# A change to a kernel

A Trainium2 kernel in raw Bass. Each change is traced through the code before it is run; then its result is given, and at the end why.

## The inputs

From the reference program:

~~~python
kernel_name = 'mk_decoder_preln_d2_seqx_r8_1da5e3'
~~~

The reference program's inputs, by name, type and shape:

~~~text
x: float32 [32, 64, 256]
ctx_2048: float32 [32, 64, 256]
L0_attn_wq_codes: float32 [256, 2048]
L0_attn_wq_scales: float32 [8, 2048]
L0_attn_bq: float32 [2048]
L0_attn_wk_codes: float32 [256, 2048]
L0_attn_wk_scales: float32 [8, 2048]
L0_attn_bk: float32 [2048]
L0_attn_wv_codes: float32 [256, 2048]
L0_attn_wv_scales: float32 [8, 2048]
L0_attn_bv: float32 [2048]
L0_attn_wo_codes: float32 [2048, 256]
L0_attn_wo_scales: float32 [64, 256]
L0_attn_bo: float32 [256]
L0_xattn_wq: float32 [256, 2048]
L0_xattn_wk: float32 [256, 512]
L0_xattn_wv: float32 [256, 512]
L0_xattn_wo: float32 [2048, 256]
L0_xattn_wk_ctx: float32 [256, 512]
L0_xattn_wv_ctx: float32 [256, 512]
L0_xattn_q_norm_w: float32 [128]
L0_xattn_k_norm_w: float32 [128]
L0_ffn_w_gate: float32 [256, 1024]
L0_ffn_w_up: float32 [256, 1024]
L0_ffn_w_down: float32 [1024, 256]
L1_attn_Wq: float32 [256, 256]
L1_attn_Wk: float32 [256, 64]
L1_attn_Wv: float32 [256, 64]
L1_attn_Wo: float32 [256, 256]
L1_ffn_gate_weight: float32 [32, 256]
L1_ffn_gate_up_proj: float32 [32, 192, 256]
L1_ffn_down_proj: float32 [32, 256, 96]
L1_ffn_similarity: float32 [32, 32]
~~~

## The kernel

This version passes the check below. Parts that the changes do not touch are left out, as marked.

~~~python
import numpy as np
from contextlib import ExitStack, contextmanager
import concourse.bass as bass
from concourse import mybir
F32 = mybir.dt.float32
F16 = mybir.dt.float16
I32 = mybir.dt.int32
BF16 = mybir.dt.bfloat16
ALU = mybir.AluOpType
ACT = mybir.ActivationFunctionType
AX = mybir.AxisListType
P = 128
B, S, D = 32, 64, 256
# ... lines 14 to 16 left out
SUBS = 4
# ... lines 18 to 22 left out
        self.sem = core.sem(name)
        self.per = per
    def at(self, i, k):
        return i * self.per + (self.per + k)
# ... lines 27 to 55 left out
        self.ps = ctx.enter_context(nc.psum_tensor("ps", [P, 8, 512], F32))
# ... lines 57 to 59 left out
        self.ident = base.take([P, P], F32)
# ... lines 61 to 126 left out
def spread(ap, n):
    return ap.unsqueeze(len(ap.shape)).broadcast_to([*ap.shape, n])
# ... lines 129 to 133 left out
def credit(eng, *tallies):
    for t in tallies:
        eng.sem_inc(t.sem, t.per)
def product(nc, out, stationary, moving, start, stop, group=True):
    pairs = [(a, b) for x, a in enumerate(stationary) for y, b in enumerate(moving) if x + y < 2]
    for n, (a, b) in enumerate(pairs):
        last = nc.tensor.matmul(out, a, b, start=start and n == 0, stop=stop and n == len(pairs) - 1,
                                skip_group_check=not group)
    return last
ATTN_HEADS, ATTN_HD = 16, 128
# ... lines 144 to 167 left out
def attn_stage(core, w, jobs=(), first=0):
    nc, ps = core.nc, core.ps
    Q, K, V, SC, T, O, A = 0, 1, 2, 3, 4, 5, (6, 7)
    region = Region(core, AT_ATTN)
    sb = lambda shape, dt=F32: region.take(shape, dt)
    bias, bo = sb([P, 3, ATTN_HEADS]), sb([P, D])
# ... lines 174 to 179 left out
    top, total, inv = (sb([P, 2, SUBS]) for _ in range(3))
    shift, e = (sb([P, 2, SUBS, S]) for _ in range(2))
    prob = sb([P, 2, SUBS, P])
# ... lines 183 to 185 left out
    sem = lambda name: core.sem("attn_" + name)
# ... lines 187 to 191 left out
    tally = lambda name, per: Tally(core, "attn_" + name, per)
# ... lines 193 to 197 left out
    maxed, shifted, summed, inverse = (tally(c, ATTN_HEADS) for c in ("maxed", "shifted", "summed", "inverse"))
    exped = tally("exped", ATTN_HEADS)
    probs = tally("probs", 2 * ATTN_HEADS)
# ... lines 201 to 204 left out
    o_lo = tally("o_lo", ATTN_HEADS)
    projected = tally("projected", ATTN_HEADS)
    added = tally("added", SUBS)
    raw = w.raw(core)
    with nc.Block() as block:
# ... lines 210 to 304 left out
        def _(act):
# ... lines 306 to 311 left out
            def body(i, alive):
                for t in range(ATTN_HEADS):
# ... lines 314 to 332 left out
                    if alive(h):
# ... lines 334 to 336 left out
                        nc.scalar.activation(oT[0][:, h % 2, :], ps[:, O, :], ACT.Identity, bias=bias[:, 2, hh:hh + 1]).then_inc(o_hi.sem, 1)
            steps(act, body)
        @block.vector
        def _(dve):
# ... lines 341 to 348 left out
            for t in range(TILES + lag):
# ... lines 350 to 353 left out
                if t >= lag:
# ... lines 355 to 357 left out
                    nc.vector.tensor_tensor(x_all[1][part], ps[:, (Q, K, V, SC)[c % ATTN_RING], 0:D].rearrange("p (k q) -> p k q", q=P),
                                            x_all[0][part], ALU.subtract).then_inc(s_lo, 1)
            dve.wait_ge(s_lo, TILES)
            dve.wait_ge(s_small, ATTN_SMALL)
            def body(i, alive):
                for t in range(ATTN_HEADS):
# ... lines 364 to 370 left out
                    if alive(h):
                        dve.wait_ge(scored.sem, scored.at(i, h + 1))
                        nc.vector.tensor_reduce(top[:, h % 2, :], scores[:, h % 2], AX.X, ALU.max).then_inc(maxed.sem, 1)
                        dve.wait_ge(maxed.sem, maxed.at(i, h + 1))
                        dve.wait_ge(exped.sem, exped.at(i, h - 1))
                        nc.vector.tensor_tensor(shift[:, h % 2], scores[:, h % 2], spread(top[:, h % 2, :], S), ALU.subtract).then_inc(shifted.sem, 1)
                        dve.wait_ge(exped.sem, exped.at(i, h + 1))
                        dve.wait_ge(probs.sem, probs.at(i, 2 * h - 2))
                        nc.vector.tensor_reduce(total[:, h % 2, :], e[:, h % 2], AX.X, ALU.add).then_inc(summed.sem, 1)
                        dve.wait_ge(summed.sem, summed.at(i, h + 1))
                        nc.vector.reciprocal(inv[:, h % 2, :], total[:, h % 2, :]).then_inc(inverse.sem, 1)
                    if alive(t):
# ... lines 383 to 385 left out
                        nc.vector.tensor_scalar(kT[:, h % 2, :], ps[:, K, :], bias[:, 1, h:h + 1], None, ALU.add).then_inc(k_kept.sem, 1)
                    h = t - 3
                    if alive(h):
# ... lines 389 to 391 left out
                        nc.vector.scalar_tensor_tensor(out=oT[1][:, h % 2, :], in0=ps[:, O, :], scalar=bias[:, 2, hh:hh + 1], in1=oT[0][:, h % 2, :],
                                                       op0=ALU.add, op1=ALU.subtract).then_inc(o_lo.sem, 1)
                    if alive(t - 4) and t == 3:
                        dve.wait_ge(s_biased, TILES)
                        dve.wait_ge(projected.sem, projected.at(i, 0))
                        for s in range(SUBS):
                            xs = core.x[:, (i - 1) * SUBS + s, :]
                            nc.vector.tensor_tensor(xs, ps[:, A[s // 2], s % 2 * D:(s % 2 + 1) * D], xs, ALU.add).then_inc(added.sem, 1)
                        for s in range(SUBS):
                            dve.wait_ge(added.sem, added.before(i, s + 1))
# ... lines 402 to 404 left out
        def _(pool):
            credit(pool, probs)
            nc.gpsimd.memset(prob[:, :, :, :], 0.0).then_inc(s_cleared, 1)
            pool.wait_ge(s_cleared, 1)
            def make(j):
                src, sc, dst = raw[j]
# ... lines 411 to 414 left out
                nc.gpsimd.tensor_tensor(dst, a, b, ALU.mult).then_inc(s_made, 1)
# ... lines 416 to 420 left out
            for i in range(STEPS + 1):
                alive = (lambda k: k >= 0) if i == 0 else (lambda k: k < 0) if i == STEPS else (lambda k: True)
                for t in range(ATTN_HEADS):
                    h = t - 1
                    if done < len(raw):
                        if alive(h - 1):
                            pool.wait_ge(probs.sem, probs.at(i, 2 * h))
# ... lines 428 to 431 left out
                    if alive(h):
                        pool.wait_ge(inverse.sem, inverse.at(i, h + 1))
                        pool.wait_ge(turned.sem, turned.at(i, h - 1))
                        for b in range(2):
                            r = slice(b * S, (b + 1) * S)
                            nc.gpsimd.tensor_tensor(prob[r, h % 2, :, b * S:(b + 1) * S], e[r, h % 2], spread(inv[r, h % 2, :], S),
                                                    ALU.mult).then_inc(probs.sem, 1)
                    if i == 0:
                        if alive(h):
                            pool.wait_ge(probs.sem, probs.at(i, 2 * h + 2))
# ... lines 442 to 445 left out
                    if 1 <= i < STEPS and later < len(jobs):
                        pool.wait_ge(probs.sem, probs.at(i, 2 * h + 2))
# ... lines 448 to 450 left out
CROSS_HEADS, CROSS_KVH, CROSS_HD = 16, 4, 128
CROSS_REP = CROSS_HEADS // CROSS_KVH
CROSS_GW = CROSS_REP * CROSS_HD
CROSS_SCALE = 1.0 / float(np.sqrt(CROSS_HD))
CROSS_RMS_EPS = 1e-6
CROSS_UNITS = SUBS * CROSS_KVH
CROSS_TURNS = 2 + CROSS_KVH
CROSS_NORMS = 2 * CROSS_KVH + CROSS_HEADS
CROSS_KEYS = 2 * S
class CrossWeights:
    def __init__(self, region):
        self.q = [region.take([P, KD, CROSS_HEADS * CROSS_HD], F16) for p in range(2)]
        self.kv = [region.take([P, 4, KD, CROSS_KVH * CROSS_HD], F16) for p in range(2)]
# ... lines 464 to 474 left out
def cross_stage(core, w, jobs=(), first=0):
    nc, ps = core.nc, core.ps
    QP, KVP, TQ, SC, PT, O, ACC, LNB = range(8)
    tally = lambda name, per: Tally(core, "x_" + name, per)
    xn = tally("xn", SUBS)
    xn_turned = tally("xn_turned", SUBS)
    x_hi = tally("x_hi", SUBS)
    x_lo = tally("x_lo", SUBS)
    c_hi, c_lo = tally("c_hi", SUBS), tally("c_lo", SUBS)
    kv_ready, q_ready = tally("kv_ready", CROSS_UNITS), tally("q_ready", CROSS_UNITS)
    kv_kept, q_kept = tally("kv_kept", CROSS_UNITS), tally("q_kept", CROSS_UNITS)
    squared = tally("squared", SUBS * CROSS_TURNS)
    summed = tally("summed", SUBS * CROSS_TURNS)
# ... lines 488 to 497 stand in the diff
    mixed, o_hi, o_lo = tally("mixed", CROSS_UNITS), tally("o_hi", CROSS_UNITS), tally("o_lo", CROSS_UNITS)
    projected = tally("projected", CROSS_UNITS)
    added = tally("added", SUBS)
    s_ctx = [core.sem("x_ctx0"), core.sem("x_ctx1")]
# ... lines 502 to 504 left out
    with ExitStack() as own:
        def sb(name, shape, dt):
            return region.take(shape, dt)
# ... lines 508 to 510 left out
        root = sb("root", [P, 3, CROSS_NORMS], F32)
        qs = sb("qs", [P, 2, CROSS_KVH, CROSS_GW], F32)
        ks = sb("ks", [P, 2, CROSS_KVH * CROSS_HD], F32)
        cRaw = sb("cRaw", [P, 2, KD, P], F32)
        v = sb("v", [P, SUBS, 2, CROSS_KVH * CROSS_HD], F32)
        square = sb("square", [P, 2, CROSS_GW], F32)
        sums, rms = sb("sums", [P, 2, CROSS_NORMS], F32), sb("rms", [P, 2, CROSS_NORMS], F32)
# ... lines 518 to 532 stand in the diff
            return ([0, 1], [2], [3, 4], [5])[g]
        def unit(t, lag):
            k = t - lag
            return k, k // CROSS_KVH, k % CROSS_KVH
        @block.sync
        def _(sp):
            for n, name in enumerate(("cos", "sin", "L0_xattn_q_norm_w", "L0_xattn_k_norm_w")):
                sp.dma_start(raw[:, n, :], core.ins[name]).then_inc(s_const, 16)
            sp.dma_start(maskf[:, :], core.ins["mask"]).then_inc(s_const, 16)
            stage_weights(core, sp, jobs, first)
        @block.tensor
        def _(pe):
            credit(pe, xn_turned, kv_ready, q_ready, turned, scored, p_turned, mixed, projected)
            def body(i, alive):
                for t in range(CROSS_UNITS):
                    k, s, g = unit(t, L_TURN)
                    if alive(k) and g == 0:
                        pe.wait_ge(xn.sem, xn.at(i, s + 1))
                        pe.wait_ge(x_lo.sem, x_lo.at(i, s))
                        for c in range(KD):
                            last = nc.tensor.transpose(ps[:, LNB, c * P:(c + 1) * P], xnorm[:, s % 2, c * P:(c + 1) * P], core.ident[:, :])
                        last.then_inc(xn_turned.sem, 1)
                    k, s, g = unit(t, L_PROJ)
                    if alive(k):
                        src = cT if g % 2 == 0 else xT
                        if g == 0:
                            pe.wait_ge(c_lo.sem, c_lo.at(i, s + 1))
                            pe.wait_ge(x_lo.sem, x_lo.at(i, s + 1))
# ... lines 561 to 565 left out
                        pe.wait_ge(squared.sem, squared.at(i, CROSS_TURNS * s + min(g, 2) + g))
                        for c in range(KD):
                            last = product(nc, ps[:, QP, :], [q[:, s % 2, c, :] for q in xT], [q[:, c, g * CROSS_GW:(g + 1) * CROSS_GW] for q in w.q], c == 0, c == KD - 1)
                        last.then_inc(q_ready.sem, 1)
                    k, s, g = unit(t, L_SCORE)
# ... lines 571 to 578 stand in the diff
                                last = nc.tensor.matmul(ps[:, SC, c * CROSS_KEYS:(c + 1) * CROSS_KEYS], qT[:, k % 2, b, r * P:(r + 1) * P],
                                                        kT[:, s % 2, g, b, :], start=False, stop=True, skip_group_check=True)
                        last.then_inc(scored.sem, 1)
                    k, s, g = unit(t, L_MIX)
                    if alive(k):
                        pe.wait_ge(pT_kept.sem, pT_kept.at(i, k + 1))
                        pe.wait_ge(o_lo.sem, o_lo.at(i, k))
                        for b in range(2):
                            last = nc.tensor.matmul(ps[:, O, b * CROSS_REP * S:(b + 1) * CROSS_REP * S], v[:, s % SUBS, b, g * CROSS_HD:(g + 1) * CROSS_HD],
# ... lines 588 to 590 left out
                    if alive(k):
                        pe.wait_ge(probs.sem, probs.at(i, k + 1))
                        pe.wait_ge(pT_kept.sem, pT_kept.at(i, k))
                        for c in range(4):
                            last = nc.tensor.transpose(ps[:, PT, c * P:(c + 1) * P], prob[:, k % 2, c, :], core.ident[:, :])
                        last.then_inc(p_turned.sem, 1)
                    k, s, g = unit(t, L_FLIP)
# ... lines 598 to 604 stand in the diff
                            last.then_inc(turned.sem, 1)
                    k, s, g = unit(t, L_OUT)
                    if alive(k):
                        pe.wait_ge(o_lo.sem, o_lo.at(i, k + 1))
                        if g == 0:
                            pe.wait_ge(added.sem, added.at(i, s))
                        for r in range(CROSS_REP):
                            last = product(nc, ps[:, ACC, 0:D], [q[:, k % 2, r, :] for q in oT], [q[:, g * CROSS_REP + r, :] for q in w.out],
                                           g == 0 and r == 0, g == CROSS_KVH - 1 and r == CROSS_REP - 1)
                        last.then_inc(projected.sem, 1)
                    k, s, g = unit(t, L_FLIP)
# ... lines 616 to 622 stand in the diff
                            last.then_inc(turned.sem, 1)
            steps(pe, body)
        @block.scalar
        def _(act):
            credit(act, x_hi, kv_kept, q_kept, squared, turn_kept, exped, pT_kept, o_hi)
            def body(i, alive):
                for t in range(CROSS_UNITS):
                    k, s, g = unit(t, L_TURN)
                    if alive(k) and g == 0:
                        act.wait_ge(xn_turned.sem, xn_turned.at(i, s + 1))
                        act.wait_ge(q_ready.sem, q_ready.at(i, CROSS_KVH * (s - 1)))
                        nc.scalar.activation(xT[0][:, s % 2], ps[:, LNB, 0:D].rearrange("p (c q) -> p c q", c=KD), ACT.Copy).then_inc(x_hi.sem, 1)
                    k, s, g = unit(t, L_PROJ)
                    if alive(k):
                        act.wait_ge(kv_ready.sem, kv_ready.at(i, k + 1))
                        if g < 2:
                            n = CROSS_TURNS * s + 2 * g
                            act.wait_ge(roped.sem, roped.at(i, CROSS_TURNS * (s - 1) + g + 1))
                            nc.scalar.activation(ks[:, g, :], ps[:, KVP, :], ACT.Copy)
                            act.wait_ge(summed.sem, summed.at(i, n - 1))
                            nc.scalar.activation(square[:, n % 2, :], ps[:, KVP, :], ACT.Square, scale=CROSS_SCALE).then_inc(squared.sem, 1)
                            act.wait_ge(squared.sem, squared.at(i, n + 1))
                            act.sem_inc(kv_kept.sem, 1)
                        else:
                            half = g - 2
                            act.wait_ge(mixed.sem, mixed.at(i, CROSS_KVH * (s - 3)))
                            nc.scalar.activation(v[half * S:(half + 1) * S, s % SUBS, 0, :], ps[0:S, KVP, :], ACT.Copy)
                            nc.scalar.activation(v[half * S:(half + 1) * S, s % SUBS, 1, :], ps[S:P, KVP, :], ACT.Copy).then_inc(kv_kept.sem, 1)
                        act.wait_ge(q_ready.sem, q_ready.at(i, k + 1))
                        n = CROSS_TURNS * s + min(g + 1, 2) + g
                        act.wait_ge(roped.sem, roped.at(i, CROSS_TURNS * (s - 2) + g + 3))
                        nc.scalar.activation(qs[:, s % 2, g, :], ps[:, QP, :], ACT.Copy).then_inc(q_kept.sem, 1)
                        act.wait_ge(summed.sem, summed.at(i, n - 1))
# ... lines 656 to 664 stand in the diff
                        act.wait_ge(projected.sem, projected.at(i, k - 1))
                        nc.scalar.activation(oT[0][:, k % 2].rearrange("p r (b q) -> p b r q", b=2),
                                             ps[:, O, :].rearrange("p (b r q) -> p b r q", b=2, r=CROSS_REP), ACT.Copy).then_inc(o_hi.sem, 1)
                    k, s, g = unit(t, L_PTURN)
# ... lines 669 to 673 left out
                    if alive(k):
                        for u in turns_at(g):
                            n = CROSS_TURNS * s + u
                            act.wait_ge(turned.sem, turned.at(i, n + 1))
                            if u < 2:
                                act.wait_ge(scored.sem, scored.at(i, CROSS_KVH * (s - 1)))
                                nc.scalar.activation(kT[:, s % 2, :, :, u * S:(u + 1) * S],
                                                     ps[:, TQ, :].rearrange("p (g b m) -> p g b m", g=CROSS_KVH, b=2), ACT.Copy).then_inc(turn_kept.sem, 1)
                            else:
                                kq = CROSS_KVH * s + u - 2
                                act.wait_ge(scored.sem, scored.at(i, kq - 1))
                                nc.scalar.activation(qT[:, kq % 2].rearrange("p b (r q) -> p r b q", r=CROSS_REP),
                                                     ps[:, TQ, :].rearrange("p (r b q) -> p r b q", r=CROSS_REP, b=2), ACT.Copy).then_inc(turn_kept.sem, 1)
            steps(act, body)
# ... lines 688 to 694 stand in the diff
                for n in range(2):
                    nc.vector.tensor_tensor(table[:, n, 0, :], raw[:, 0, :], raw[:, 2 + n, :], ALU.mult)
# ... lines 697 to 703 stand in the diff
                for t in range(CROSS_UNITS):
                    k, s, g = unit(t, 0)
                    if alive(k) and g == 0:
                        dve.wait_ge(xn_turned.sem, xn_turned.at(i, s - 1))
                        normalise(core, dve, xnorm[:, s % 2, :], i * SUBS + s).then_inc(xn.sem, 1)
# ... lines 709 to 711 left out
                    if alive(k):
                        for u in turns_at(g):
                            n = CROSS_TURNS * s + u
# ... lines 715 to 717 left out
                            dve.wait_ge(joined.sem, joined.at(i, n - 1))
                            a4, b4, s4 = (q.rearrange("p (r d) -> p r d", d=CROSS_HD) for q in (ropeA[:, n % 4, :], ropeB[:, n % 2, :], src))
                            if u == 0:
                                last = nc.vector.tensor_tensor(a4, s4, raw[:, 3, :].unsqueeze(1).broadcast_to([P, CROSS_REP, CROSS_HD]), ALU.mult)
                            else:
                                nc.vector.tensor_tensor(a4, s4, tab[:, 0, :].unsqueeze(1).broadcast_to([P, CROSS_REP, CROSS_HD]), ALU.mult)
                                for a, b in ((0, half), (half, 0)):
                                    last = nc.vector.tensor_tensor(b4[:, :, a:a + half], s4[:, :, b:b + half],
                                                                   tab[:, 1, a:a + half].unsqueeze(1).broadcast_to([P, CROSS_REP, half]), ALU.mult)
                            last.then_inc(roped.sem, 1)
                    k, s, g = unit(t, L_SCORE)
                    if alive(k):
                        sc = ps[:, SC, :].rearrange("p (c m) -> p c m", c=4)
# ... lines 731 to 738 stand in the diff
                        nc.vector.tensor_tensor(xT[1][:, s % 2], ps[:, LNB, 0:D].rearrange("p (c q) -> p c q", c=KD),
                                                xT[0][:, s % 2], ALU.subtract).then_inc(x_lo.sem, 1)
                    k, s, g = unit(t, L_PROJ)
                    if alive(k):
                        for n, row in {0: [(0, 0), (1, 2)], 1: [(2, 1), (3, 3)], 2: [(4, 4)], 3: [(5, 5)]}[g]:
                            dve.wait_ge(squared.sem, squared.at(i, CROSS_TURNS * s + n + 1))
                            if n == 0:
                                dve.wait_ge(rooted.sem, rooted.at(i, RSQRT_STEPS * (s - 1)))
                            nc.vector.tensor_reduce(sums[:, s % 2, row * CROSS_KVH:(row + 1) * CROSS_KVH],
# ... lines 748 to 754 stand in the diff
                        dve.wait_ge(o_hi.sem, o_hi.at(i, k + 1))
                        nc.vector.tensor_tensor(oT[1][:, k % 2].rearrange("p r (b q) -> p b r q", b=2),
                                                ps[:, O, :].rearrange("p (b r q) -> p b r q", b=2, r=CROSS_REP),
                                                oT[0][:, k % 2].rearrange("p r (b q) -> p b r q", b=2), ALU.subtract).then_inc(o_lo.sem, 1)
                    k, s, g = unit(t, L_SCORE)
                    if alive(k):
                        dve.wait_ge(exped.sem, exped.at(i, k + 1))
                        dve.wait_ge(probs.sem, probs.at(i, k - 1))
                        nc.vector.tensor_reduce(total[:, k % 2, :], e[:, k % 2], AX.X, ALU.add).then_inc(totalled.sem, 1)
                        dve.wait_ge(totalled.sem, totalled.at(i, k + 1))
                        nc.vector.reciprocal(inv[:, k % 2, :], total[:, k % 2, :]).then_inc(inverse.sem, 1)
                    k, s, g = unit(t, L_OUT)
                    if alive(k) and g == CROSS_KVH - 1:
                        dve.wait_ge(projected.sem, projected.at(i, k + 1))
                        tile = core.x[:, i * SUBS + s, :]
                        nc.vector.tensor_tensor(tile, ps[:, ACC, 0:D], tile, ALU.add).then_inc(added.sem, 1)
                        dve.wait_ge(added.sem, added.at(i, s + 1))
                        measure(core, dve, i * SUBS + s)
# ... lines 773 to 779 stand in the diff
            load_context(0)
            load_context(1)
            for i in range(STEPS + 1):
                alive = (lambda k: k >= 0) if i == 0 else (lambda k: k < 0) if i == STEPS else (lambda k: True)
                for t in range(CROSS_UNITS):
                    k, s, g = unit(t, L_ROPE)
                    if alive(k):
                        if g == 0:
                            pool.wait_ge(rooted.sem, rooted.at(i, RSQRT_STEPS * (s + 1)))
                        for u in turns_at(g):
                            n = CROSS_TURNS * s + u
                            pool.wait_ge(roped.sem, roped.at(i, n + 1))
                            a = ropeA[:, n % 4, :]
                            if u > 0:
                                nc.gpsimd.tensor_tensor(a, a, ropeB[:, n % 2, :], ALU.add).then_inc(joined.sem, 1)
# ... lines 795 to 802 stand in the diff
                        pool.wait_ge(p_turned.sem, p_turned.at(i, k - 1))
                        nc.gpsimd.tensor_tensor(prob[:, k % 2], e[:, k % 2], spread(inv[:, k % 2, :], CROSS_KEYS), ALU.mult).then_inc(probs.sem, 1)
                    k, s, g = unit(t, 0)
                    if alive(k) and g == 0:
# ... lines 807 to 809 left out
                        pool.wait_ge(kv_ready.sem, kv_ready.at(i, CROSS_KVH * (s - 1)))
                        pool.sem_inc(core.passed, 1)
                        nc.gpsimd.tensor_copy(cT[0][:, s % 2], src).then_inc(c_hi.sem, 1)
                        pool.wait_ge(c_hi.sem, c_hi.at(i, s + 1))
                        nc.gpsimd.tensor_tensor(cT[1][:, s % 2], src, cT[0][:, s % 2], ALU.subtract).then_inc(c_lo.sem, 1)
                        if tile + 2 < TILES:
                            pool.wait_ge(c_lo.sem, c_lo.at(i, s + 1))
                            load_context(tile + 2)
                    if i < STEPS:
                        a, b = (len(jobs) * (i * CROSS_UNITS + t + c) // (STEPS * CROSS_UNITS) for c in (0, 1))
# ... lines 820 to 839 left out
def ffn_stage(core, w, jobs=(), first=0):
    nc, ps = core.nc, core.ps
    G, U, ACC, R = (0, 1), (2, 3), (4, 5), 6
    region = Region(core, AT_FFN)
    sb = lambda shape, dt=F32: region.take(shape, dt)
# ... lines 845 to 853 left out
    sem = lambda name: core.sem("ffn_" + name)
    s_settled, s_normed, s_turned, s_xhi, s_xlo = (sem(c) for c in ("stats", "normed", "turned", "xhi", "xlo"))
    s_gate, s_up, s_silu, s_h, s_mag = (sem(c) for c in ("gate", "up", "silu", "h", "mag"))
    s_beats, s_votes, s_kept, s_hi, s_lo, s_down, s_added = (sem(c) for c in ("beats", "votes", "kept", "hi", "lo", "down", "added"))
    BEATS, VOTES = 4, 7
    with nc.Block() as block:
# ... lines 860 to 863 left out
        def _(pool):
            def norm(j):
                pool.wait_ge(s_turned, KD * j)
                for s in range(SUBS):
                    tile = j * SUBS + s
                    nc.gpsimd.tensor_scalar(xnorm[:, s, :], core.x[:, tile, :], core.meanvar[:, tile, 0:1], core.rstd[:, tile, :],
                                            ALU.subtract, ALU.mult).then_inc(s_normed, 1)
            pool.wait_ge(s_settled, 1)
            norm(0)
            for e in range(FFN_UNITS + FFN_LAG):
# ... lines 874 to 876 left out
                if 0 <= k < FFN_UNITS:
                    pool.wait_ge(s_hi, k + 1)
                    nc.gpsimd.tensor_tensor(hT[1][:, k % FFN_MEMBERS], h[:, k // FFN_MEMBERS % 2, k % FFN_MEMBERS], hT[0][:, k % FFN_MEMBERS],
                                            ALU.subtract).then_inc(s_lo, 1)
# ... lines 881 to 884 left out
        def _(dve):
            settle(core, dve, "ffn")
            dve.drain().then_inc(s_settled, 1)
            def x_lo(j, c):
                dve.wait_ge(s_xhi, KD * j + c + 1)
                nc.vector.tensor_tensor(xT[1][:, j % 2, c], ps[:, R, :], xT[0][:, j % 2, c], ALU.subtract).then_inc(s_xlo, 1)
            def gated(k):
# ... lines 892 to 896 left out
                nc.vector.tensor_tensor(h[:, k // FFN_MEMBERS % 2, k % FFN_MEMBERS], ps[:, U[k % 2], :], silu[:, k % 2], ALU.mult).then_inc(s_h, 1)
# ... lines 898 to 912 left out
            def vote(g):
# ... lines 914 to 916 left out
                nc.vector.tensor_tensor(votes[:, 1], w0[:, 1], b0[:, 0], ALU.subtract).then_inc(s_votes, 1)
                nc.vector.tensor_tensor(votes[:, 2], b0[:, 1], w1[:, 0], ALU.subtract).then_inc(s_votes, 1)
                nc.vector.tensor_tensor(votes[:, 3], b0[:, 1], w1[:, 1], ALU.add).then_inc(s_votes, 1)
            def keep(g):
                dve.wait_ge(s_votes, VOTES * (g + 1))
                dve.wait_ge(s_mag, FFN_MEMBERS * (g + 1))
                for f, (least, op) in enumerate(((2.0, ALU.is_ge), (1.0, ALU.is_ge), (0.0, ALU.is_ge), (1.0, ALU.is_le))):
                    hv = h[:, g % 2, f]
                    nc.vector.scalar_tensor_tensor(out=hv, in0=votes[:, f], scalar=least, in1=hv, op0=op, op1=ALU.mult).then_inc(s_kept, 1)
# ... lines 926 to 1021 left out
CH_HEADS = CH_SETS * CH_RGS
# ... lines 1023 to 1026 left out
CH_SCALE = 0.5
# ... lines 1028 to 1040 left out
def channel_stage(core, keys):
    nc, ps = core.nc, core.ps
    A, T, O = (0, 2), (4, 5, 6), 7
    kp = keys.rows
    region = Region(core, (AT_CHANNEL_K[1], AT_CHANNEL[1]))
    sb = lambda shape, dt=F32: region.take(shape, dt)
# ... lines 1047 to 1055 left out
    oo, inv = sb([P, 2, D]), sb([P, 2, D])
    total, part = sb([P, 2, CH_HEADS * D // P]), sb([P, 2, CH_HEADS * D // P])
    od = nc.dram_tensor("ch_out", (TILES, CH_RGS, 2, 32, D), F32, kind="Internal").ap()
    rd = nc.dram_tensor("ch_inverse", (TILES, CH_HEADS, D), F32, kind="Internal").ap()
    sem = lambda name: core.sem("ch_" + name)
# ... lines 1061 to 1064 left out
    s_inverse, s_divided, s_finished = sem("inverse"), sem("divided"), sem("finished")
# ... lines 1066 to 1075 left out
    with nc.Block() as block:
# ... lines 1077 to 1209 left out
        def _(act):
            for b in range(CH_SLOTS + CH_HALF):
                for g in range(CH_RGS):
                    if b < CH_SLOTS:
# ... lines 1214 to 1217 left out
                        nc.scalar.activation(pT[:, b % 3, g], ps[:, T[n % len(T)], :].rearrange("p (u t) -> p u t", u=KD), ACT.Exp,
                                             scale=CH_SCALE).then_inc(s_exped, 1)
# ... lines 1220 to 1226 left out
        def _(dve):
            settle(core, dve, "ch")
            dve.drain().then_inc(s_ones, 1)
            def top(user, t, half_pair):
# ... lines 1231 to 1307 left out
ALIBI_HEADS, ALIBI_KVH, ALIBI_HD = 16, 4, 16
ALIBI_PAIRS = 2
ALIBI_UNITS = SUBS * ALIBI_PAIRS
# ... lines 1311 to 1324 left out
def alibi_stage(core, w, keys):
    nc, ps = core.nc, core.ps
    LNB, QB, KB_, VB, SC, PT, O, ACC = range(8)
    tally = lambda name, per: Tally(core, "al_" + name, per)
    normed, x_lo = tally("normed", SUBS), tally("x_lo", SUBS)
# ... lines 1330 to 1333 left out
    biased, maxed, shifted, totalled, inverse = (tally(c, ALIBI_UNITS) for c in ("biased", "maxed", "shifted", "totalled", "inverse"))
    exped, probs = tally("exped", ALIBI_UNITS), tally("probs", ALIBI_UNITS)
    p_turned, pT_kept = tally("p_turned", ALIBI_UNITS), tally("pT_kept", ALIBI_UNITS)
    mixed, o_hi, o_lo = tally("mixed", ALIBI_UNITS), tally("o_hi", ALIBI_UNITS), tally("o_lo", ALIBI_UNITS)
    projected, added = tally("projected", SUBS), tally("added", SUBS)
# ... lines 1339 to 1341 left out
    c_hi, c_lo, s_ones, k_in = (core.sem("al_" + c) for c in ("c_hi", "c_lo", "c_ones", "k_in"))
    L_TURN, L_PROJ, L_SCORE, L_PROB, L_PTURN, L_MIX, L_OUT = 1, 2, 4, 5, 7, 7, 8
    region = Region(core, AT_FFN)
    sb = lambda name, shape, dt: region.take(shape, dt)
# ... lines 1346 to 1350 left out
    bias = sb("bias", [P, ALIBI_KVH, S], F32)
    logits, e, prob = (sb(c, [P, 2, 8, S], F32) for c in ("logits", "e", "prob"))
    top, total, inv = (sb(c, [P, 2, 8], F32) for c in ("top", "total", "inv"))
# ... lines 1354 to 1360 left out
    with nc.Block() as block:
# ... lines 1362 to 1445 left out
        def _(act):
            credit(act, x_hi, q_kept, k_kept, v_kept, exped, pT_kept, o_hi)
            act.wait_ge(s_zero, 2)
            def body(i, alive):
                for t in range(ALIBI_UNITS):
# ... lines 1451 to 1461 left out
                    if alive(k) and a == 0:
# ... lines 1463 to 1473 left out
                        for j in range(8):
                            last = nc.scalar.activation(kT[:, s % 2, :, j, :], ps[:, KB_, 0:P].rearrange("p (b k) -> p b k", b=2), ACT.Copy,
                                                        scale=core.headmask[:, j:j + 1])
# ... lines 1477 to 1575 left out
def moe_stage(core, w):
    nc, ps = core.nc, core.ps
    G, U, CW, ACC, R = (0, 1), (2, 3), 4, (5, 6), 7
    tally = lambda name, per: Tally(core, "moe_" + name, per)
# ... lines 1580 to 1592 left out
    added = tally("added", SUBS)
    s_const, s_out, s_setup = core.sem("moe_const"), core.sem("out"), core.sem("moe_setup")
    region = Region(core, AT_MOE)
    sb = lambda shape, dt=F32: region.take(shape, dt)
# ... lines 1597 to 1629 left out
    with nc.Block() as block:
# ... lines 1631 to 1737 left out
        def _(dve):
# ... lines 1739 to 1741 left out
            def set_up():
# ... lines 1743 to 1745 left out
                nc.vector.tensor_tensor(router[1], router_raw, router[0], ALU.subtract).then_inc(s_setup, 1)
                nc.vector.tensor_scalar(unit_diag, core.ident, -1.0, 1.0, ALU.mult, ALU.add).then_inc(s_setup, 1)
                dve.wait_ge(s_setup, 4)
                nc.vector.tensor_tensor(simdiag, simdiag, unit_diag, ALU.mult).then_inc(s_setup, 1)
                dve.wait_ge(s_setup, 5)
                nc.vector.tensor_tensor(simdiag, simdiag, core.ident, ALU.add).then_inc(s_setup, 1)
# ... lines 1752 to 1797 left out
            def body(i, alive):
# ... lines 1799 to 1804 left out
                for t in range(MOE_UNITS):
# ... lines 1806 to 1810 left out
                    if alive(t) and t in (1, 2):
                        c = t - 1
                        dve.wait_ge(next_hi.sem, next_hi.at(i, c + 1))
                        nc.vector.tensor_tensor(nextT[1][:, c, :], ps[:, R, :], nextT[0][:, c, :], ALU.subtract).then_inc(next_lo.sem, 1)
# ... lines 1815 to 1837 left out
                    if alive(t) and t == 14:
                        dve.wait_ge(cw_hi.sem, cw_hi.at(i, 1))
                        nc.vector.tensor_tensor(cwn[MOE_EXPERTS:2 * MOE_EXPERTS, :], ps[0:MOE_EXPERTS, R, :], cwn[0:MOE_EXPERTS, :], ALU.subtract).then_inc(cw_lo.sem, 1)
# ... lines 1841 to 1847 left out
                    if alive(e):
# ... lines 1849 to 1852 left out
                        nc.vector.tensor_tensor(hv, ps[:, U[e % 2], :], silu[:, e % 2, :], ALU.mult).then_inc(gated.sem, 1)
                    e = unit(t, MOE_FRONT + 1)
                    if alive(e):
                        dve.wait_ge(h_hi.sem, h_hi.at(i, e + 1))
                        nc.vector.tensor_tensor(hT[1][:, e % 2, :], h[:, e % 2, :], hT[0][:, e % 2, :], ALU.subtract).then_inc(h_lo.sem, 1)
                    e = unit(t, MOE_FRONT)
                    if alive(e):
# ... lines 1860 to 1862 left out
                        nc.vector.tensor_tensor(hv, ps[:, CW, :], hv, ALU.mult).then_inc(weighed.sem, 1)
                    e = unit(t, MOE_FRONT + 2)
                    if alive(e) and e % MOE_UNITS == MOE_UNITS - 1:
                        dve.wait_ge(down.sem, down.at(i, e + 1))
                        for s in range(SUBS):
                            tile = core.x[:, (i - 1) * SUBS + s, :]
                            nc.vector.tensor_tensor(tile, ps[:, ACC[s // 2], s % 2 * D:(s % 2 + 1) * D], tile, ALU.add).then_inc(added.sem, 1)
# ... lines 1870 to 1873 left out
        core = Core(nc, ctx, ins, out)
# ... lines 1875 to 1894 left out
def constants():
    half = CROSS_HD // 2
    inv = (1.0 / 10000.0 ** (np.arange(0, CROSS_HD, 2, dtype=np.float32) / CROSS_HD)).astype(np.float32)
    angle = np.outer(np.arange(S, dtype=np.float32), inv).astype(np.float32)
    angle = np.concatenate([angle, angle], -1)
    sine = np.sin(angle)
# ... lines 1901 to 1907 stand in the diff
    alibi = np.where(future[:, None, :], np.float32(-1e30), slopes[None, :, None] * rel[:, None, :])
    row = np.arange(P)
    column = np.arange(MOE_EXPERTS * MOE_FF) // MOE_FF
    select = (row[:, None] % MOE_EXPERTS == column[None]) & (row[:, None] < 2 * MOE_EXPERTS)
    f32 = lambda a: np.ascontiguousarray(a, dtype=np.float32)
    return {
        "ident": np.eye(P, dtype=np.float32),
        "headmask": f32(row[:, None] // ALIBI_HD == np.arange(8)[None]),
        "cos": f32(np.tile(np.cos(angle), (2, 1))),
        "sin": f32(np.tile(sine, (2, 1))),
        "mask": f32(mask),
        "alibi": f32(alibi),
        "iota": f32(np.tile(np.arange(MOE_EXPERTS), (P, 1))),
        "select": np.ascontiguousarray(select.reshape(P, MOE_UNITS, P), dtype=np.float16),
    }
def kernel(**inputs):
    import concourse.bacc as bacc
    from concourse.bass_utils import run_bass_kernel_spmd
    a = {name: np.asarray(value) for name, value in inputs.items()}
# ... lines 1927 to 1953 left out
~~~

## The check

Each version is built for the chip and then run in the instruction-level simulator with its race detector on. The run must end, and the outputs must be finite and agree with the reference within bounds. A version can fail by a data race, a semaphore race, a deadlock, NaN or inf, wrong values, a read of memory that it has not written, or a refusal by the build. The simulator fills memory that was never written with NaN and refuses most reads of bytes that still belong to an earlier tile.

## Change 1, to the kernel above

~~~diff
--- before.py
+++ after.py
@@ -488,10 +488,11 @@
     rooted = tally("rooted", SUBS * RSQRT_STEPS)
     roped = tally("roped", SUBS * CROSS_TURNS)
     joined = tally("joined", SUBS * CROSS_TURNS)
-    scaled = tally("scaled", SUBS * CROSS_TURNS)
+    scaled = tally("scaled", SUBS * 2)
+    scales_set = tally("scales_set", SUBS * 4)
     turned, turn_kept = tally("turned", SUBS * CROSS_TURNS), tally("turn_kept", SUBS * CROSS_TURNS)
     scored = tally("scored", CROSS_UNITS)
-    maxed, shifted, totalled, inverse = (tally(c, CROSS_UNITS) for c in ("maxed", "shifted", "totalled", "inverse"))
+    maxed, negated, totalled, inverse = (tally(c, CROSS_UNITS) for c in ("maxed", "negated", "totalled", "inverse"))
     exped = tally("exped", CROSS_UNITS)
     probs = tally("probs", CROSS_UNITS)
     p_turned, pT_kept = tally("p_turned", CROSS_UNITS), tally("pT_kept", CROSS_UNITS)
@@ -518,15 +519,15 @@
         ropeA, ropeB = sb("ropeA", [P, 4, CROSS_GW], F32), sb("ropeB", [P, 2, CROSS_GW], F32)
         kT = sb("kT", [P, 2, CROSS_KVH, 2, CROSS_KEYS], F32)
         qT = sb("qT", [P, 2, 2, CROSS_REP * S], F32)
-        top, total, inv = (sb(c, [P, 2, 4], F32) for c in ("top", "total", "inv"))
-        shift, prob = (sb(c, [P, 2, 4, CROSS_KEYS], F32) for c in ("shift", "prob"))
-        e = shift
+        top, negtop, total, inv = (sb(c, [P, 2, 4], F32) for c in ("top", "negtop", "total", "inv"))
+        qscale = sb("qscale", [P, 2, CROSS_KVH, 2, 2], F32)
+        e, prob = (sb(c, [P, 2, 4, CROSS_KEYS], F32) for c in ("e", "prob"))
         pT = sb("pT", [P, 2, 2, CROSS_REP * S], F32)
         oT = [sb(f"oT{p}", [P, 2, CROSS_REP, P], F16) for p in range(2)]
         raw = sb("raw", [P, 4, CROSS_HD], F32)
         table = sb("table", [P, 2, 2, CROSS_HD], F32)
-        mask = sb("mask", [P, 4, CROSS_KEYS], BF16)
-        maskf = sb("maskf", [P, CROSS_KEYS], F32)
+        mask = sb("mask", [P, 4, S], BF16)
+        maskf = sb("maskf", [P, S], F32)
         ident = sb("ident", [P, P], BF16)
         block = own.enter_context(nc.Block())
         def turns_at(g):
@@ -571,8 +572,8 @@
                     if alive(k):
                         pe.wait_ge(s_tables, 1)
                         pe.wait_ge(turn_kept.sem, turn_kept.at(i, CROSS_TURNS * s + g + 3))
-                        pe.wait_ge(shifted.sem, shifted.at(i, k))
-                        nc.tensor.matmul(ps[:, SC, :], ident[:, :], mask[:, :, :].rearrange("p a b -> p (a b)"), start=True, stop=False, skip_group_check=True)
+                        pe.wait_ge(exped.sem, exped.at(i, k))
+                        nc.tensor.matmul(ps[:, SC, :].rearrange("p (c m) -> p c m", c=4)[:, :, S:CROSS_KEYS], ident[:, :], mask[:, :, :], start=True, stop=False, skip_group_check=True)
                         for b in range(2):
                             for r in range(2):
                                 c = b * 2 + r
@@ -598,7 +599,10 @@
                     if alive(k):
                         for u in turns_at(g)[0:1]:
                             n = CROSS_TURNS * s + u
-                            pe.wait_ge(scaled.sem, scaled.at(i, n + 1))
+                            if u < 2:
+                                pe.wait_ge(scaled.sem, scaled.at(i, 2 * s + u + 1))
+                            else:
+                                pe.wait_ge(joined.sem, joined.at(i, n + 1))
                             pe.wait_ge(turn_kept.sem, turn_kept.at(i, n))
                             for r in range(CROSS_REP):
                                 last = nc.tensor.transpose(ps[:, TQ, r * P:(r + 1) * P], ropeA[:, n % 4, r * CROSS_HD:(r + 1) * CROSS_HD], core.ident[:, :])
@@ -616,7 +620,10 @@
                     if alive(k):
                         for u in turns_at(g)[1:2]:
                             n = CROSS_TURNS * s + u
-                            pe.wait_ge(scaled.sem, scaled.at(i, n + 1))
+                            if u < 2:
+                                pe.wait_ge(scaled.sem, scaled.at(i, 2 * s + u + 1))
+                            else:
+                                pe.wait_ge(joined.sem, joined.at(i, n + 1))
                             pe.wait_ge(turn_kept.sem, turn_kept.at(i, n))
                             for r in range(CROSS_REP):
                                 last = nc.tensor.transpose(ps[:, TQ, r * P:(r + 1) * P], ropeA[:, n % 4, r * CROSS_HD:(r + 1) * CROSS_HD], core.ident[:, :])
@@ -656,9 +663,12 @@
                         nc.scalar.activation(square[:, n % 2, :], ps[:, QP, :], ACT.Square, scale=CROSS_SCALE).then_inc(squared.sem, 1)
                     k, s, g = unit(t, L_SCORE)
                     if alive(k):
-                        act.wait_ge(shifted.sem, shifted.at(i, k + 1))
+                        act.wait_ge(negated.sem, negated.at(i, k + 1))
                         act.wait_ge(probs.sem, probs.at(i, k - 1))
-                        nc.scalar.activation(e[:, k % 2], shift[:, k % 2], ACT.Exp, scale=CROSS_SCALE).then_inc(exped.sem, 1)
+                        for c in range(4):
+                            last = nc.scalar.activation(e[:, k % 2, c, :], ps[:, SC, c * CROSS_KEYS:(c + 1) * CROSS_KEYS], ACT.Exp,
+                                                        bias=negtop[:, k % 2, c:c + 1], scale=qscale[:, s % 2, g].rearrange("p b r -> p (b r)")[:, c:c + 1])
+                        last.then_inc(exped.sem, 1)
                     k, s, g = unit(t, L_MIX)
                     if alive(k):
                         act.wait_ge(mixed.sem, mixed.at(i, k + 1))
@@ -688,7 +698,7 @@
         @block.vector
         def _(dve):
             settle(core, dve, "x")
-            credit(dve, xn, x_lo, summed, rooted, roped, maxed, shifted, totalled, inverse, o_lo, added)
+            credit(dve, xn, x_lo, summed, rooted, roped, maxed, negated, totalled, inverse, o_lo, added)
             half = CROSS_HD // 2
             def make_tables():
                 dve.wait_ge(s_const, 80)
@@ -697,7 +707,7 @@
                     for a, b in ((0, half), (half, 0)):
                         nc.vector.tensor_tensor(table[:, n, 1, a:a + half], raw[:, 1, a:a + half], raw[:, 2 + n, b:b + half], ALU.mult)
                 nc.vector.tensor_copy(ident[:, :], core.ident[:, :])
-                nc.vector.tensor_copy(mask[:, :, :], maskf[:, :].unsqueeze(1).broadcast_to([P, 4, CROSS_KEYS]))
+                nc.vector.tensor_copy(mask[:, :, :], maskf[:, :].unsqueeze(1).broadcast_to([P, 4, S]))
                 dve.drain().then_inc(s_tables, 1)
                 dve.wait_ge(s_tables, 1)
             def body(i, alive):
@@ -731,8 +741,9 @@
                         dve.wait_ge(scored.sem, scored.at(i, k + 1))
                         nc.vector.tensor_reduce(top[:, k % 2, :], sc, AX.X, ALU.max).then_inc(maxed.sem, 1)
                         dve.wait_ge(maxed.sem, maxed.at(i, k + 1))
-                        dve.wait_ge(probs.sem, probs.at(i, k - 1))
-                        nc.vector.tensor_tensor(shift[:, k % 2], sc, spread(top[:, k % 2, :], CROSS_KEYS), ALU.subtract).then_inc(shifted.sem, 1)
+                        dve.wait_ge(scales_set.sem, scales_set.at(i, 4 * (s + 1)))
+                        nc.vector.scalar_tensor_tensor(out=negtop[:, k % 2, :], in0=top[:, k % 2, :], scalar=-1.0, in1=qscale[:, s % 2, g].rearrange("p b r -> p (b r)"),
+                                                       op0=ALU.mult, op1=ALU.mult).then_inc(negated.sem, 1)
                     k, s, g = unit(t, 1)
                     if alive(k) and g == 0:
                         dve.wait_ge(x_hi.sem, x_hi.at(i, s + 1))
@@ -748,7 +759,8 @@
                                                     square[:, n % 2, :].rearrange("p (r d) -> p r d", d=CROSS_HD), AX.X, ALU.add).then_inc(summed.sem, 1)
                         if g == CROSS_KVH - 1:
                             dve.wait_ge(summed.sem, summed.at(i, CROSS_TURNS * (s + 1)))
-                            dve.wait_ge(scaled.sem, scaled.at(i, CROSS_TURNS * (s - 1)))
+                            dve.wait_ge(scaled.sem, scaled.at(i, 2 * (s - 1)))
+                            dve.wait_ge(scales_set.sem, scales_set.at(i, 4 * (s - 1)))
                             rsqrt(core, dve, rooted, i, RSQRT_STEPS * s, sums[:, s % 2, :], CROSS_RMS_EPS, rms[:, s % 2, :], root)
                     k, s, g = unit(t, L_MIX)
                     if alive(k):
@@ -773,7 +785,7 @@
             steps(dve, body)
         @block.gpsimd
         def _(pool):
-            credit(pool, c_hi, c_lo, joined, scaled, probs)
+            credit(pool, c_hi, c_lo, joined, scaled, scales_set, probs)
             ctx = core.ins["ctxT"].rearrange("(k p) n -> p k n", p=P)
             def load_context(tile):
                 pool.dma_start(cRaw[:, tile % 2], ctx[:, :, tile * P:(tile + 1) * P]).then_inc(s_ctx[tile % 2], 16)
@@ -795,8 +807,16 @@
                                 pool.wait_ge(joined.sem, joined.at(i, n + 1))
                             else:
                                 pool.sem_inc(joined.sem, 1)
-                            a4 = a.rearrange("p (r d) -> p r d", d=CROSS_HD)
-                            nc.gpsimd.tensor_tensor(a4, a4, spread(rms[:, s % 2, u * CROSS_KVH:(u + 1) * CROSS_KVH], CROSS_HD), ALU.mult).then_inc(scaled.sem, 1)
+                            if u < 2:
+                                a4 = a.rearrange("p (r d) -> p r d", d=CROSS_HD)
+                                nc.gpsimd.tensor_tensor(a4, a4, spread(rms[:, s % 2, u * CROSS_KVH:(u + 1) * CROSS_KVH], CROSS_HD), ALU.mult).then_inc(scaled.sem, 1)
+                        if g == 0:
+                            pool.wait_ge(exped.sem, exped.at(i, CROSS_KVH * (s - 1)))
+                            heads = rms[:, s % 2, 2 * CROSS_KVH:CROSS_NORMS].rearrange("p (g r h) -> p g r h", r=2, h=2)
+                            for b in range(2):
+                                for r in range(2):
+                                    nc.gpsimd.tensor_scalar(qscale[r * S:(r + 1) * S, s % 2, :, b, :], heads[b * S:(b + 1) * S, :, :, r], CROSS_SCALE, None,
+                                                            ALU.mult).then_inc(scales_set.sem, 1)
                     k, s, g = unit(t, L_PROB)
                     if alive(k):
                         pool.wait_ge(inverse.sem, inverse.at(i, k + 1))
@@ -1901,7 +1921,7 @@
     sine[:, :half] *= -1
     query, key = np.arange(P) % S, np.arange(S)
     future = key[None, :] > query[:, None]
-    mask = np.concatenate([np.zeros((P, S)), np.where(future, -1e9, 0.0)], 1)
+    mask = np.where(future, -1e30, 0.0)
     start = 2.0 ** (-2.0 ** (-(np.log2(ALIBI_HEADS) - 3)))
     slopes = np.array([start * start ** n for n in range(ALIBI_KVH)], np.float32)
     rel = (key[None, :] - query[:, None]).astype(np.float32)
~~~

### Trace

1. Hunks in order.
- Tallies: `scaled` becomes 8 per step, `scales_set` (16 per step) is new, `shifted` becomes `negated`.
- Buffers: `shift` goes, `e` stands alone, `negtop` [P,2,4] and `qscale` [P,2,4,2,2] are new, `mask` and `maskf` shrink to S columns.
- PE score: waits on `exped` instead of `shifted`; the mask matmul writes only columns S:128 of each 128-column block of bank SC.
- PE flips (twice): `scaled` for u<2, `joined` for u≥2.
- ACT: four Exp reading bank SC directly, with `negtop` as bias and `qscale` as scale.
- DVE: credit list, mask copy, `negtop` replacing the subtraction, two waits before `rsqrt`.
- Pool: credit list, rms scaling only for u<2, four `tensor_scalar` writing `qscale` at g==0.
- Constants: mask is [128,64], fill -1e30.

2. Counts. `at(i,k) = i*per + per + k`, and `credit` adds `per`. Per s, `scaled` gets two increments (u=0,1, both at g=0): 8 per step. PE at i=0, s=0 waits for 9 and 10; at s=3 for 15 and 16; these match. `scales_set` gets 4 per s, 16 per step; DVE's `4*(s+1)` gives 20 for i=0, s=0, the count after the fourth write. `joined` still gets one increment per u, so `n+1` holds. `negated` and `exped` get one per unit. All are credited.

3. Mask matmul. The output [128,4,64] has block step 128 and the moving operand has 256 columns, inside one bank. The Trainium skill, "PSUM — Partial Sum Buffer", states that a first matmul clears the written-bits of the whole bank and sets them only on the columns it addresses, and that a later matmul without the flag overwrites where the bit is clear. Score block c with `start=False` therefore overwrites columns 0:64 and adds onto the mask in 64:128. All 512 columns are written. A masked entry is about -1e30; after a positive scale the Exp gives 0, and columns 0:64 keep the row maximum finite.

4. Does bank SC see two engines at once? Order for unit k: PE writes (`scored` k+1), DVE reduces (`maxed`), DVE writes `negtop` (`negated` k+1), ACT reads four blocks (`exped` k+1), PE rewrites for k+1 after `exped.at(i, k+1)`. `last.then_inc` sits on the fourth activation, and that page gives ScalarE's queue as strict FIFO with updates firing on completion. DVE's reduce ends before `negated`. The chain is serial.

5. Removed wait: DVE's `probs.at(i, k-1)` guarded `shift`, which was `e`. ACT is now the only writer of `e[:, k%2]` and keeps `act.wait_ge(probs.sem, probs.at(i, k - 1))`. Pool's product for k-2 follows `inverse`, which follows DVE's sum of `e`, so both readers are done.

6. Is `negtop[:, k%2]` overwritten while Exp of k-2 reads it? DVE waits `scored` k+1; PE issued those matmuls after `exped.at(i,k)`, covering units up to k-1. For `top`: the `negtop` instruction of k-2 precedes Exp k-2, which precedes `scored` k+1. Both close through PE's wait.

7. `qscale[:, s%2]` reuse. Pool waits `exped.at(i, 4*(s-1))`, so every Exp of tile s-2 is done, and so is every `negtop` of s-2, which precedes its Exp. ACT's read follows `negated`, which follows DVE's `scales_set` wait. For i=0, s=0 the value is 16-4=12, met by the credit of 16. The `rms` read follows `rooted` at g==0; the rewrite of `rms[:, s%2]` waits for `scales_set.at(i, 4*(s-1))`, all four reads of s-2.

8. Is `ropeA` still safe for u≥2 without `scaled`? PE waits `joined` n+1, the last write of the slot. The lines guarding DVE's rewrite of `ropeA[:, n%4]` (715 to 717) are left out; `scaled` kept its name with a new `per`, so any use there would matter, and none is printed.

9. Deadlock? The lag constants are left out. Pool's new wait at unit 4s of the rope lag needs Exp of unit 4s-5. That needs scores for tile s-2, `probs` of 4s-7 and `scales_set` of s-2. With L_PROB within a few units of L_ROPE these are earlier in Pool's order: `probs` for 4s-7 is issued at t=4s-7+L_PROB, before t=4s+L_ROPE when L_PROB-L_ROPE<7. This cannot be settled fully. DVE's `scales_set` 4(s+1) wait sits at the score lag, after roping and flipping of that tile's first g+3 turns, which PE's `turn_kept` wait already requires.

10. Index layout. `qT` is written as (b, r4, q) with r4 the head in the group. Block c=b*2+r takes `qT[:, k%2, b, r*P:(r+1)*P]`, so score partition p holds head r4=2r+p//64, query p%64, batch b. The needed scale is `rms[b*64+q, 8+4g+r4]`. `sums` rows 2 to 5 hold n=1,3,4,5. `squared` order per s is n=0 (kv g0), 1 (q g0), 2 (kv g1), 3 (q g1), 4, 5, so rows 2+g are q group g, and row u=g+2 matches the old scaling. `heads[p,g,r,h]` has r4=2r+h. Pool's loop variable r picks the partition half and the last index: `qscale[half*64+q, slot, g, b, r'] = heads[b*64+q, g, r', half]*scale`, which is r4=2r'+half. The (b r) flattening gives c=2b+r'. The mapping is right, and `CROSS_SCALE` is folded in once.

11. Is the Pool instruction legal? Partitions: (b=0,r=0) 0:64→0:64; (0,1) 0:64→64:128; (1,0) 64:128→0:64; (1,1) 64:128→64:128. Two of the four move data across partitions. The Trainium skill, "GPSIMD Engine Reference", states that core k owns partitions 16k to 16k+15 for ordinary compute and that elementwise work stays on them. Read strictly, a shift by 64 lies outside a core's own slice. It names no build refusal for it. The Trainium skill, "VectorE: DVE Perf Modes", lists a partition check only between SBUF inputs of two-input instructions; this one has one input and immediates. The printed shifted writes in the passing code run on ACT and DVE from PSUM, so they settle nothing for Pool. Operands are all SBUF fp32, starting at 0 or 64, shapes [64,4,2] on both sides. The question stays open.

12. Other operands. The Exp takes PSUM input with fp32 [128,1] SBUF scale and bias. `scalar_tensor_tensor` has both inputs at partition 0, [128,4] each, and (b r) is contiguous. SBUF: `e` replaces `shift`, the masks shrink by 512+256 bytes per partition, and 32+128 bytes are added, so the total falls. -1e30 fits bf16's range.

13. Numerics: `top*scale` is rounded, then subtracted inside the fused multiply-add; the residue is a rounding error common to the row, and it cancels in the normalisation. The scale is positive, so the maximum is preserved.

14. Weighing. No fault certain on every schedule was found. The open risks, in the order met, are a refusal of the partition-shifted Pool `tensor_scalar` or the strided mask output, then a cycle through Pool's `exped` wait. The riskiest new access is ACT reading bank SC, closed by `pe.wait_ge(exped.sem, exped.at(i, k))`. The forecast is a pass, with a build refusal as the next most likely result.

Verdict before the run: it passes the check (chance of passing: 66 in 100).

### Result

The version failed with a data race.

~~~text
RaceCondition: Serialization hazard (Pool instruction with Q7 core 4 writing SBUF partitions 64-79 then Pool instruction with Q7 core 0 writing SBUF partitions 64-79): the earlier instruction is Pool instruction #249 and engine Pool is only synchronized with Pool instructions through #248 when the current instruction issues; two Q7 cores both reading, or both writing, the same 16 SBUF partitions at the same time can corrupt data and hang the Pool engine (seen on trn2 hardware). Make the Pool engine wait for the earlier instruction's completion before it issues the current one.
Earlier instruction:
I-8713 :  PL TensorTensor wait:S[x_joined]>=26 out=[dt.float32@arena_set+27304:[[52480, 128], [1, 512]]] in=[dt.float32@arena_set+27304:[[52480, 128], [1, 512]], dt.float32@arena_set+26748:[[52480, 128], [1, 4], [0, 128]]] op=AluOpType.mult  update:S[x_scaled]++1
Current instruction:
I-8716 :  PL TensorScalarPtr out=[dt.float32@arena_set+3391688:[[52480, 64], [4, 4], [1, 2]]] in=[dt.float32@arena_set+26753:[[52480, 64], [2, 8]], 0.08838834764831843] op0=AluOpType.mult reverse0=False op1=AluOpType.bypass reverse1=False apply_transpose=False is_tensor_scalar_addr=False is_scalar_tensor_tensor=False is_tensor_tensor_scan=False negate_second_output=False  update:S[x_scales_set]++1
~~~

## Trying a fix

The message says core 4 writes partitions 64-79 in I-8713, the full-width rms scaling of `ropeA` for u=1 (its wait, joined>=26, is 24+1+1). I-8716 is the `qscale` write with b=0, r=1: output offset 3391688 exceeds 64*52480, so it starts at partition 64, where core 0 takes 64-79. Pool knows completion only through #248, because nothing waits for #249's `scaled` increment. Change 1's four `tensor_scalar` lines set this off. The same slip exists behind them: they touch 64-127 with cores 0-3, and the next full-width instruction, `prob` or another, uses cores 4-7 there with no wait on `scales_set`. A repair needs Pool waits on both sides of the group. Inside it, each block of 16 partitions keeps one core.

~~~diff
--- before.py
+++ after.py
@@ -813,4 +813,5 @@
                         if g == 0:
                             pool.wait_ge(exped.sem, exped.at(i, CROSS_KVH * (s - 1)))
+                            pool.wait_ge(scaled.sem, scaled.at(i, 2 * (s + 1)))
                             heads = rms[:, s % 2, 2 * CROSS_KVH:CROSS_NORMS].rearrange("p (g r h) -> p g r h", r=2, h=2)
                             for b in range(2):
@@ -818,4 +819,5 @@
                                     nc.gpsimd.tensor_scalar(qscale[r * S:(r + 1) * S, s % 2, :, b, :], heads[b * S:(b + 1) * S, :, :, r], CROSS_SCALE, None,
                                                             ALU.mult).then_inc(scales_set.sem, 1)
+                            pool.wait_ge(scales_set.sem, scales_set.at(i, 4 * (s + 1)))
                     k, s, g = unit(t, L_PROB)
                     if alive(k):
~~~

At i=0, s=0 the first wait is for 8+2=10, met by both scalings; the second is for 16+4=20, met by the four writes. Both count only Pool's own earlier increments, so neither adds a cycle. Every full-width instruction is then complete before the cores shift, and the shifted group is complete before the next one. No buffer grows. The remaining risk is a fault the early stop hid, in the strided mask or the left-out lines. Chance of passing: 84 in 100.

The patched version passed the check.

The run confirms that the two waits together pass the check; it was not run on a chip, and no run tested either wait alone, so the one on `scales_set` rests on the code. The text before the run says that nothing waits for the `scaled` increment of #249; PE does wait for it before its flips, and what was missing was a wait by Pool before the group. The patch cures the fault and keeps all of change 1. It gives up only the overlap of Q7 cores around the group of four. The printed lines show no further place to mend.

## Why change 1 failed

The deciding rule comes from the message: two Q7 cores must not both write, or both read, the same 16 partitions at once, even in different buffers. The GPSIMD page cited in step 11 says consecutive Pool instructions are no barrier between cores. Before the change, Pool's printed operands in `cross_stage` all started at partition 0. The message says that the hazard, which can corrupt data and hang the Pool engine, was seen on trn2 hardware; this version was not run on a chip.

The trace in hindsight. Step 11 listed the shifts, "(0,1) 0:64→64:128", but asked only "Is the Pool instruction legal?" and ended "The question stays open." It never looked at the Pool neighbours and passed over the no-barrier warning on the page it cited.

Step 7 evaluated the `exped` wait, 12 against the credit of 16, but only for `qscale` reuse. That credit meets the wait at once, so it does not hold Pool back behind the scaling.

The build accepted the shift. The fixed map that step 11 relied on fails for an operand that does not start at partition 0, because the cores are counted from the operand's start partition. The write (1,1), which shifts nothing, starts at 64 and has the same hazard.

Step 14 named the wrong riskiest access. Its open risks (the shifted `tensor_scalar`, the strided mask output, the `exped` wait) all remain in the patched version, which passes. The counts in steps 2, 7 and 12 recount correctly.

To carry over. When a change adds a GpSimd instruction with an operand that starts at another partition than its Pool neighbours' operands, work out which Q7 core touches each block of 16 partitions. Where two different cores would both read, or both write, a block, check that a wait makes the earlier Pool instruction complete before Pool issues the later one, on entering the new instruction and on leaving it, even where the buffers differ.
